# A change to a kernel

A Trainium2 kernel in raw Bass. Each change is traced through the code before it is run; then its result is given, and at the end why.

## The inputs

From the reference program:

~~~python
kernel_name = 'mk_dlrm_tower_d1_rec_r8_e1ff2c'
~~~

The reference program's inputs, by name, type and shape:

~~~text
r_bottom_mlp_out: float32 [512, 128]
ids: int32 [512, 27]
tbl_0: float32 [125000, 128]
tbl_1: float32 [12500, 128]
tbl_2: float32 [1000, 128]
tbl_3: float32 [1000, 128]
tbl_4: float32 [1250, 128]
tbl_5: float32 [1250, 128]
tbl_6: float32 [12500, 128]
tbl_7: float32 [12500, 128]
tbl_8: float32 [1250, 128]
tbl_9: float32 [12500, 128]
tbl_10: float32 [1000, 128]
tbl_11: float32 [1000, 128]
tbl_12: float32 [1000, 128]
tbl_13: float32 [12500, 128]
tbl_14: float32 [1000, 128]
tbl_15: float32 [1000, 128]
tbl_16: float32 [1250, 128]
tbl_17: float32 [1000, 128]
tbl_18: float32 [12500, 128]
tbl_19: float32 [1250, 128]
tbl_20: float32 [1000, 128]
tbl_21: float32 [1000, 128]
tbl_22: float32 [1250, 128]
tbl_23: float32 [12500, 128]
tbl_24: float32 [12500, 128]
tbl_25: float32 [1000, 128]
tbl_26: float32 [1000, 128]
W_top1: float32 [607, 512]
b_top1: float32 [512]
W_top2: float32 [512, 256]
b_top2: float32 [256]
W_top3: float32 [256, 1]
~~~

## The kernel

This version passes the check below. Parts that the changes do not touch are left out, as marked.

~~~python
from contextlib import ExitStack
from itertools import combinations
import concourse.bass as bass
from concourse import mybir
F32 = mybir.dt.float32
F16 = mybir.dt.float16
I16 = mybir.dt.int16
F32R = mybir.dt.float32r
I32 = mybir.dt.int32
ALU = mybir.AluOpType
ACT = mybir.ActivationFunctionType
# ... lines 12 to 20 stand in the diff
HALF = 4
# ... lines 22 to 33 stand in the diff
    tiles = 3
    extra = cols - 2 * tiles * PER_GRAM
    short = [extra + 1 + tiles * (PER_GRAM - 1 - r) for r in range(PER_GRAM)]
    long = [cols + 1 - tiles * (PER_GRAM - r) for r in range(PER_GRAM)]
# ... lines 38 to 40 left out
    assert extra >= 0 and cols < QUAD
    for r in range(PER_GRAM):
        assert free_row[r] >= long[r] + tiles - 1 and free_row[r] + short[r] + tiles - 1 <= QUAD - (r < PER_GRAM - 1)
    assert extra_row >= long[-1] + extra - 1
# ... lines 45 to 51 stand in the diff
            if f in one_hot:
                continue
            if runs and runs[-1][-1] == f - 1 and len(runs[-1]) < 4:
                runs[-1].append(f)
# ... lines 56 to 65 stand in the diff
    N1, N2 = w2.shape
    CHUNKS = B // P
    COLS = FEAT - 1
    TILES, EXTRA, SHORT, LONG, FREE_ROW, EXTRA_ROW = pair_slots(FEAT)
    STAGE = EXTRA + TILES
    GROUPS = P // PER_GRAM
# ... lines 72 to 112 stand in the diff
            return ctx.enter_context(nc.sbuf_tensor(name, shape, dt))
        def ps(name, shape):
            return ctx.enter_context(nc.psum_tensor(name, shape, F32))
        def sem(name):
# ... lines 117 to 125 stand in the diff
        rows = sb("rows", [P, 2, len(slot), D])
        ET = sb("ET", [P, CHUNKS, P // SIDE, QUAD, SIDE])
        Z = sb("Z", [P, 2, 2 * STAGE, P])
        W1Z = sb("W1Z", [P, TILES, N1])
        W1A_B = sb("W1A_B", [P, 2, N1])
# ... lines 131 to 135 left out
        warm = sb("warm", [P, P], F16)
# ... lines 137 to 139 left out
        y = sb("y", [P, CHUNKS])
        pT = [ps(f"pT{i}", [P, BANK]) for i in range(2)]
        pG = ps("pG", [P, BANKS * BANK])
        pH = ps("pH", [P, K1 * P])
# ... lines 144 to 151 stand in the diff
        tbl_half_in = sem("tbl_half_in")
        bot_in = sem("bot_in")
        w1ab_in = sem("w1ab_in")
        weights_in = sem("weights_in")
        w1z_in = sem("w1z_in")
        rows_in = [[sem(f"rows_in_{c}_{i}") for i in range(RUNS[c])] for c in range(CHUNKS)]
        ident_zero = sem("ident_zero")
        ident_done = sem("ident_done")
        row_i_done = sem("row_i_done")
        row_f_done = sem("row_f_done")
        high_done = sem("high_done")
        low_done = sem("low_done")
        hot_done = sem("hot_done")
        away_done = sem("away_done")
# ... lines 166 to 171 stand in the diff
        transposed = sem("transposed")
        et_act = sem("et_act")
        et_dve = sem("et_dve")
        grams = sem("grams")
        z_act = sem("z_act")
        z_dve = sem("z_dve")
        packed = [sem(f"packed_{c}") for c in range(CHUNKS)]
# ... lines 179 to 181 left out
        dense1 = sem("dense1")
        z_zeroed = sem("z_zeroed")
        ones_done = sem("ones_done")
# ... lines 185 to 189 left out
        block = ctx.enter_context(nc.Block())
        def mover(i):
            return (et_dve, et_act)[i % 2]
        def moved_until(c, i):
            return sum(len(range(i % 2, RUNS[b], 2)) for b in range(c)) + i // 2 + 1
        def transposed_until(c, i):
            return sum(RUNS[:c]) + i + 1
# ... lines 197 to 220 stand in the diff
            n = SHORT[r] + TILES - 1
            return eng.dma_start(Z[QUAD * r + FREE_ROW[r]:QUAD * r + FREE_ROW[r] + n, c % 2, STAGE + EXTRA:2 * STAGE, :],
                                 Z[QUAD * r:QUAD * r + n, c % 2, EXTRA:STAGE, :])
        def pack_extra(eng, c):
            at = P - QUAD
            return eng.dma_start(Z[at + EXTRA_ROW:at + EXTRA_ROW + EXTRA, c % 2, STAGE + EXTRA:STAGE + 2 * EXTRA, :],
                                 Z[at:at + EXTRA, c % 2, 0:EXTRA, :])
        @block.sync
        def _(sp):
            sp.dma_start(ids_sb[:, :], ids.rearrange("(p c) f -> p (c f)", c=CHUNKS)).then_inc(ids_in, 16)
            for g, members in enumerate(groups):
# ... lines 232 to 251 stand in the diff
            sp.dma_start(b2_sb[:, :], b2.rearrange("(a n) -> a n", a=1).to_broadcast([P, N2])).then_inc(weights_in, 16)
            sp.dma_start(W2S[:, :, :], w2.rearrange("(k p) n -> p k n", p=P)).then_inc(weights_in, 16)
            sp.dma_start(W3S[:, :], w3.rearrange("n a -> a n").to_broadcast([P, N2])).then_inc(weights_in, 16)
# ... lines 255 to 264 stand in the diff
        @block.gpsimd
        def _(pool):
# ... lines 267 to 273 stand in the diff
                    if c >= 2:
                        pool.wait_ge(transposed, transposed_until(c - 2, max(
                            j for j, before in enumerate(runs[c - 2]) if set(before) & set(run))))
# ... lines 277 to 281 left out
            pool.wait_ge(z_dve, UNITS_BY[LAST])
            pool.wait_ge(z_act, UNITS_BY[LAST])
            pack(pool, LAST, PER_GRAM - 1).then_inc(packed_pool, 16)
        def move_run(engine_copy, eng, c, i):
            eng.wait_ge(transposed, transposed_until(c, i))
            f0, n = runs[c][i][0], len(runs[c][i])
            engine_copy(ET[:, c, :, f0:f0 + n, :].rearrange("d q f a -> d f q a"),
# ... lines 289 to 296 stand in the diff
            at = g0 * PER_GRAM
            for s in (2 * half, 2 * half + 1):
# ... lines 299 to 345 stand in the diff
            make_high(0, 0)
            make_high(0, 1)
            one_hot_blocks(0, act_blocks[0])
            for g in range(FULL):
                if g + 1 < FULL:
                    make_high(g + 1, 0)
                if g:
# ... lines 353 to 366 stand in the diff
                half = K1 // 2
                for k in (0, half):
                    src = pH[:, k * P:(k + half) * P]
                    if c == LAST and k == half:
                        act.wait_ge(dense1, c + 2)
                        src = pH_last[:, 0:half * P]
                    nc.scalar.activation(H1T[:, k:k + half, :].rearrange("n k p -> n (k p)"),
                                         src, ACT.Relu).then_inc(h1_done, 1)
            def runs_of(c, first, end):
                for i in range(first, end):
                    if i % 2 == 1:
# ... lines 378 to 400 stand in the diff
            act.wait_ge(z_act, UNITS_BY[LAST])
            pack(nc.scalar, LAST, PER_GRAM // 2).then_inc(packed_act, 16)
            pack_extra(nc.scalar, LAST).then_inc(packed_act, 16)
            relu_h1(LAST)
        @block.vector
        def _(dve):
# ... lines 407 to 413 stand in the diff
            nc.vector.memset(ones[:, :], 1.0).then_inc(ones_done, 1)
            dve.wait_ge(row_f_done, 1)
# ... lines 416 to 440 stand in the diff
                    dve.wait_ge(weights_in, 3 * 16)
                if c:
                    dve.wait_ge(y_done, c)
                h2 = pF_last
                if c < LAST:
                    nc.vector.tensor_tensor(H2[:, :], pF[:, :], b2_sb[:, :], ALU.add).then_inc(h2_done, 1)
                    dve.wait_ge(h2_done, c + 1)
                    h2 = H2
                nc.vector.scalar_tensor_tensor(out=H2[:, :], in0=h2[:, :], scalar=0.0, in1=W3S[:, :],
                                               op0=ALU.max, op1=ALU.mult, accum_out=y[:, c:c + 1]).then_inc(y_done, 1)
            def runs_of(c, first, end):
# ... lines 452 to 474 stand in the diff
            for k in (0, K1 // 2):
                nc.vector.tensor_scalar(H1T[:, k:k + K1 // 2, :].rearrange("n k p -> n (k p)"), pH[:, k * P:(k + K1 // 2) * P],
                                        0.0, None, ALU.max).then_inc(h1_done, 1)
            dense3(LAST - 1)
            dense3(LAST)
        @block.tensor
        def _(pe):
            def free_pt(use):
                k = pt_order.index(use)
                if k >= 2:
                    before = pt_order[k - 2]
                    pe.wait_ge(mover(before[1]), moved_until(*before))
                return pT[k % 2]
            def transpose_run(c, i):
                pe.wait_ge(rows_in[c][i], 16 * len(runs[c][i]))
                bank = free_pt((c, i))
                for x, f in enumerate(runs[c][i]):
                    last = nc.tensor.transpose(bank[:, x * P:(x + 1) * P], rows[:, c % 2, slot[f], :], ident[:, :])
# ... lines 493 to 499 stand in the diff
                for k in range(K1):
                    if k % (K1 // 2) == 0:
                        pe.wait_ge(h1_done, 2 * c + k // (K1 // 2) + 1)
                    last = nc.tensor.matmul((pF if c < LAST else pF_last)[:, :], H1T[:, k, :], W2S[:, k, :],
                                            start=k == 0 and c < LAST, stop=k == K1 - 1)
                last.then_inc(dense2, 1)
            pe.wait_ge(warm_done, 1)
# ... lines 507 to 551 stand in the diff
                    if c == LAST and k >= K1 // 2:
                        bank, at, clears = pH_last, k - K1 // 2, k == K1 // 2
                    done = nc.tensor.matmul(bank[:, at * P:(at + 1) * P], weights[:, k * P:(k + 1) * P], acts,
                                            start=first and clears, stop=last, skip_group_check=True)
                return done
            def dense_layer1_bottom(c, units=range(K1)):
                if c:
                    pe.wait_ge(h1_done, 2 * c)
                else:
                    pe.wait_ge(bot_in, 16)
                    pe.wait_ge(w1ab_done, 1)
                if c == LAST and K1 - 1 in units:
                    pe.wait_ge(mover(spare_use[1]), moved_until(*spare_use))
                dense_layer1(c, W1A_B[:, 0, :], botT[:, c, :], units, first=True)
            def wait_banks(k):
                if unit_before(k) is not None:
                    pe.wait_ge(z_dve, unit_before(k) + 1)
                    pe.wait_ge(z_act, unit_before(k) + 1)
            def keep_warm(k):
                wait_banks(k)
                at = gram_units[k][3] * BANK
# ... lines 573 to 590 stand in the diff
                return dense_layer1(c, W1Z[:, t, :], Z[:, c % 2, STAGE + EXTRA + t, :], units, last=t == TILES - 1)
            def wait_packed(c):
                if c < LAST:
                    pe.wait_ge(packed[c], 16 * (PER_GRAM + 1))
                else:
# ... lines 596 to 662 stand in the diff
    from concourse.bass_utils import run_bass_kernel_spmd
    n_tables = sum(name.startswith("tbl_") for name in inputs)
    tables = [np.ascontiguousarray(inputs[f"tbl_{i}"]) for i in range(n_tables)]
# ... lines 666 to 673 left out
    tiles, extra, short, long, free_row, extra_row = pair_slots(feat)
    w1_tiles = np.zeros((P, tiles, n1), w1.dtype)
    def put(f, row, t):
        at = d + f * (f - 1) // 2
# ... lines 678 to 701 left out
~~~

## The check

Each version is built for the chip and then run in the instruction-level simulator with its race detector on. The run must end, and the outputs must be finite and agree with the reference within bounds. A version can fail by a data race, a semaphore race, a deadlock, NaN or inf, wrong values, a read of memory that it has not written, or a refusal by the build. The simulator fills memory that was never written with NaN and refuses most reads of bytes that still belong to an earlier tile.

## Change 1, to the kernel above

~~~diff
--- before.py
+++ after.py
@@ -12,9 +12,9 @@
 P = 128
 QUAD = 32
 PER_GRAM = P // QUAD
-N_ONE_HOT = 11
-N_LATE = 1
-LATE_FROM = 2
+N_PAIRED = 10
+N_SINGLE = 2
+N_LONG = 1
 WARM_UP = 72
 TABLE_RING = 3
 TABLE_K = 8
@@ -22,12 +22,14 @@
 QUARTER = 2
 HOT_RING = 5
 SPLIT_RING = 3
-ACT_BLOCKS = ((7,), (3, 7))
+LONG_K = 10
+ACT_SINGLE = ((7,), (7,), (3, 7))
+ACT_PAIR = ((7,), (3, 7))
 IN_FLIGHT = 2
 ONE_HOT_ROWS = 2048
 SIDE = 2
-TOGETHER = 1
-TOGETHER_LAST = 2
+RUNS_A_GROUP = 2
+FIRST_RUNS = 2
 KEEP_WARM = 8
 def pair_slots(feat):
     cols = feat - 1
@@ -45,7 +47,9 @@
     return tiles, extra, short, long, free_row, extra_row
 def plan_tables(vocab):
     least = min(vocab)
-    small = [f for f in range(len(vocab)) if vocab[f] == least and least % TABLE_K == 0 and least < ONE_HOT_ROWS]
+    assert least % TABLE_K == 0 and least * LONG_K // TABLE_K < ONE_HOT_ROWS
+    small = [f for f in range(len(vocab)) if vocab[f] == least]
+    longer = [f for f in range(len(vocab)) if vocab[f] * TABLE_K == least * LONG_K]
     def runs_without(one_hot):
         runs = []
         for f in range(len(vocab)):
@@ -56,10 +60,9 @@
             else:
                 runs.append([f])
         return runs
-    choices = [(fs, late) for fs in combinations(small, N_ONE_HOT)
-               for late in combinations([f for f in small if f not in fs], N_LATE)]
-    one_hot, late = min(choices, key=lambda c: len(runs_without(c[0])) + len(runs_without(c[0] + c[1])))
-    return one_hot, late, runs_without(one_hot), runs_without(one_hot + late)
+    choices = [(fs, long) for fs in combinations(small, N_SINGLE + N_PAIRED) for long in combinations(longer, N_LONG)]
+    one_hot, long = min(choices, key=lambda c: len(runs_without(c[0] + c[1])))
+    return one_hot[:N_SINGLE] + long + one_hot[N_SINGLE:], runs_without(one_hot + long)
 def dlrm_tower_kernel(nc, bottom_t, ids, ids_t, tables, w1_ab, w1_tiles, w2, b2, w3, out):
     B, FEAT = ids.shape
     D = bottom_t.shape[0]
@@ -72,41 +75,40 @@
     BANKS = 4
     BANK = 512
     K1 = N1 // P
-    one_hot, late, early_runs, late_runs = plan_tables([t.shape[0] for t in tables])
-    loaded = one_hot + late
+    loaded, without = plan_tables([t.shape[0] for t in tables])
     N_ALL = len(loaded)
-    LATE_COL = LATE_FROM * P
-    singles = 2 - N_ONE_HOT % 2
-    groups = [(n,) for n in range(singles)] + [(n, n + 1) for n in range(singles, N_ONE_HOT, 2)]
+    ALONE = N_SINGLE + N_LONG
+    groups = [(n,) for n in range(ALONE)] + [(n, n + 1) for n in range(ALONE, N_ALL, 2)]
     FULL = len(groups)
-    groups += [(n,) for n in range(N_ONE_HOT, N_ALL)]
-    act_blocks = [ACT_BLOCKS[g % 2] if g < FULL else () for g in range(len(groups))]
-    ACT_HOT_BY = [sum(map(len, act_blocks[:g + 1])) for g in range(len(groups))]
-    DVE_HOT_BY = [(g + 1) * TABLE_K - ACT_HOT_BY[g] for g in range(len(groups))]
-    LOW_BY = [2 * (g + 1) for g in range(len(groups))]
-    PAIRS_BY = [sum(len(of) > 1 for of in groups[:g + 1]) for g in range(len(groups))]
+    TP = tables[loaded[0]].shape[0] // TABLE_K
+    TP16 = TP // 16 * 16
+    blocks = [tables[loaded[of[0]]].shape[0] // TP for of in groups]
+    quarters = [blocks[g] // QUARTER for g in range(FULL)]
+    halves = [-(-blocks[g] // HALF) for g in range(FULL)]
+    QUARTERS_BY = [sum(quarters[:g + 1]) for g in range(FULL)]
+    HALVES_BY = [sum(halves[:g + 1]) for g in range(FULL)]
+    half_quarters = [QUARTERS_BY[g] - quarters[g] + min((h + 1) * HALF // QUARTER, quarters[g])
+                     for g in range(FULL) for h in range(halves[g])]
+    act_blocks = [ACT_SINGLE[g] if g < ALONE else ACT_PAIR[(g - ALONE) % 2] for g in range(FULL)]
+    ACT_HOT_BY = [sum(map(len, act_blocks[:g + 1])) for g in range(FULL)]
+    DVE_HOT_BY = [sum(blocks[:g + 1]) - ACT_HOT_BY[g] for g in range(FULL)]
+    PAIRS_BY = [sum(len(of) > 1 for of in groups[:g + 1]) for g in range(FULL)]
     LAST = CHUNKS - 1
-    together = [TOGETHER] * LAST + [TOGETHER_LAST]
     sizes = [[16, 16]] * CHUNKS
-    gram_units, banks_used = [], 0
+    gram_units = []
     for c in range(CHUNKS):
         for u, n in enumerate(sizes[c]):
-            banks = -(-n * QUAD * together[c] // BANK)
-            gram_units.append((c, sum(sizes[c][:u]), n, banks_used % BANKS, banks))
-            banks_used += banks
+            gram_units.append((c, sum(sizes[c][:u]), n, len(gram_units) % BANKS))
     UNITS_BY = [sum(len(sizes[b]) for b in range(c + 1)) for c in range(CHUNKS)]
-    runs = [list(early_runs if c < LATE_FROM else late_runs) for c in range(CHUNKS)]
+    runs = [list(without) for c in range(CHUNKS)]
     end_run = runs[LAST].pop()
     runs[LAST] += [end_run[:-1], end_run[-1:]]
     RUNS = [len(runs[c]) for c in range(CHUNKS)]
     LATE_RUNS = [2 * (c == LAST) for c in range(CHUNKS)]
-    BETWEEN = [4, 2, 0]
-    early_after = [1 + (i + 1) // 2 for i in range(RUNS[0])]
-    assert max(early_after) < FULL - 1
+    early = [(c, i) for c in range(2) for i in range(RUNS[c])]
+    early_in = [min(FIRST_RUNS + j // RUNS_A_GROUP, FULL - 1) for j in range(len(early))]
+    assert RUNS[0] % 2 == 0 and sum(g == FULL - 1 for g in early_in) <= RUNS_A_GROUP
     slot = {f: i for i, f in enumerate(f for run in runs[0] for f in run)}
-    TBL_ROWS = tables[one_hot[0]].shape[0]
-    TP = TBL_ROWS // TABLE_K
-    TP16 = TP // 16 * 16
     pt_order = [(c, i) for c in range(CHUNKS) for i in range(RUNS[c])]
     with ExitStack() as ctx:
         def sb(name, shape, dt=F32):
@@ -117,9 +119,9 @@
             return ctx.enter_context(nc.semaphore(name))
         ids_sb = sb("ids_sb", [P, CHUNKS * FEAT], I32)
         ids_b = sb("ids_b", [P, TABLE_RING, 2, B], I16)
-        row_i = sb("row_i", [P, TABLE_K], I32)
-        row_f = sb("row_f", [P, TABLE_K])
-        tbl = sb("tbl", [P, TABLE_RING, 2, TABLE_K, D])
+        row_i = sb("row_i", [P, TABLE_K + LONG_K], I32)
+        row_f = sb("row_f", [P, TABLE_K + LONG_K])
+        tbl = sb("tbl", [P, TABLE_RING, 2 * TABLE_K, D])
         high = sb("high", [P, SPLIT_RING, 2, HALF, D], F32R)
         low = sb("low", [P, SPLIT_RING, 2, HALF, D], F32R)
         hot = sb("hot", [P, HOT_RING, QUARTER, 2, B], F32R)
@@ -144,8 +146,7 @@
         pF = ps("pF", [P, N2])
         spare_use = (LAST, RUNS[LAST] - 2)
         pH_last = pT[pt_order.index(spare_use) % 2]
-        last_bank = gram_units[-len(sizes[LAST])][3] * BANK
-        pF_last = pG[:, last_bank:last_bank + N2]
+        pF_last = pT[1 - pt_order.index(spare_use) % 2][:, 0:N2]
         ids_in = sem("ids_in")
         tbl_in = [sem(f"tbl_in_{n}") for n in range(N_ALL)]
         ids_b_in = [sem(f"ids_b_in_{n}") for n in range(N_ALL)]
@@ -166,6 +167,7 @@
         hot_act_done = sem("hot_act_done")
         quarters_used = sem("quarters_used")
         first_looked_up = sem("first_looked_up")
+        end_moved = sem("end_moved")
         lookup_moved = sem("lookup_moved")
         pads_done = sem("pads_done")
         w1ab_done = sem("w1ab_done")
@@ -197,24 +199,30 @@
         def units_of(c):
             return range(UNITS_BY[c] - len(sizes[c]), UNITS_BY[c])
         def unit_before(k):
-            bank, banks = gram_units[k][3:]
-            return max((j for j in range(k) if gram_units[j][3] < bank + banks and bank < sum(gram_units[j][3:])), default=None)
-        def columns(g):
-            return slice(LATE_COL if g >= FULL else 0, B)
+            return k - BANKS if k >= BANKS else None
         def lookup_bank(g, m):
-            if g >= FULL:
-                return pF[:, 0:B - LATE_COL]
-            return pG[:, (g % 2 * 2 + m) * BANK:(g % 2 * 2 + m) * BANK + B]
-        def half_slot(g, h):
-            return (2 * g + h) % SPLIT_RING
-        def hot_slot(g, k):
-            return (TABLE_K // QUARTER * g + k // QUARTER) % HOT_RING
+            at = (g % 2 * 2 + m) * BANK
+            return pG[:, at:at + B]
+        def table_blocks(g, ks):
+            count = len(groups[g])
+            if count == 1:
+                return tbl[0:TP, g % TABLE_RING, ks, :]
+            return tbl[0:TP, g % TABLE_RING, :, :].rearrange("p (m k) d -> p m k d", m=count)[:, :, ks, :]
+        def half_blocks(part, g, h):
+            count, slot_of = len(groups[g]), (HALVES_BY[g] - halves[g] + h) % SPLIT_RING
+            n = min(HALF, blocks[g] - h * HALF)
+            return part[0:TP, slot_of, 0, 0:n, :] if count == 1 else part[0:TP, slot_of, 0:count, 0:n, :]
+        def hot_block(g, k):
+            q = (QUARTERS_BY[g] - quarters[g] + k // QUARTER) % HOT_RING
+            return hot[0:TP, q, k % QUARTER, 0:len(groups[g]), :]
+        def row_number(g, k):
+            return row_f[0:TP, TABLE_K * (blocks[g] > TABLE_K) + k:TABLE_K * (blocks[g] > TABLE_K) + k + 1]
         def wait_half_free(eng, g, h):
-            before = 2 * g + h - SPLIT_RING
+            before = HALVES_BY[g] - halves[g] + h - SPLIT_RING
             if before >= 0:
-                eng.wait_ge(quarters_used, HALF // QUARTER * (before + 1))
+                eng.wait_ge(quarters_used, half_quarters[before])
         def wait_hot_free(eng, g, k):
-            before = TABLE_K // QUARTER * g + k // QUARTER - HOT_RING
+            before = QUARTERS_BY[g] - quarters[g] + k // QUARTER - HOT_RING
             if before >= 0:
                 eng.wait_ge(quarters_used, before + 1)
         def pack(eng, c, r):
@@ -232,20 +240,20 @@
                 if g >= TABLE_RING:
                     sp.wait_ge(hot_done, DVE_HOT_BY[g - TABLE_RING])
                     sp.wait_ge(away_done, ACT_HOT_BY[g - TABLE_RING])
-                    sp.wait_ge(low_done, LOW_BY[g - TABLE_RING])
-                at = columns(g)
+                    sp.wait_ge(low_done, HALVES_BY[g - TABLE_RING])
                 for m, n in enumerate(members):
                     f = loaded[n]
-                    sp.dma_start(ids_b[:, g % TABLE_RING, m, at], ids_t[f:f + 1, at].to_broadcast([P, at.stop - at.start])
+                    sp.dma_start(ids_b[:, g % TABLE_RING, m, :], ids_t[f:f + 1, :].to_broadcast([P, B])
                                  ).then_inc(ids_b_in[n], 16)
                 for m, n in enumerate(members):
                     if g < TABLE_RING and n >= IN_FLIGHT:
                         sp.wait_ge(tbl_in[n - IN_FLIGHT], 32)
-                    t = tables[loaded[n]].rearrange("(p k) d -> p k d", k=TABLE_K)
-                    for ks in ((slice(0, HALF), slice(HALF, TABLE_K)) if n == 0 else (slice(0, TABLE_K),)):
+                    t = tables[loaded[n]].rearrange("(p k) d -> p k d", k=blocks[g])
+                    for ks in ((slice(0, HALF), slice(HALF, TABLE_K)) if n == 0 else (slice(0, blocks[g]),)):
                         landed = tbl_half_in if ks.stop < TABLE_K else tbl_in[n]
-                        sp.dma_start(tbl[0:TP16, g % TABLE_RING, m, ks, :], t[0:TP16, ks, :]).then_inc(landed, 16)
-                        sp.dma_start(tbl[TP16:TP, g % TABLE_RING, m, ks, :], t[TP16:TP, ks, :]).then_inc(landed, 16)
+                        to = slice(m * TABLE_K + ks.start, m * TABLE_K + ks.stop)
+                        sp.dma_start(tbl[0:TP16, g % TABLE_RING, to, :], t[0:TP16, ks, :]).then_inc(landed, 16)
+                        sp.dma_start(tbl[TP16:TP, g % TABLE_RING, to, :], t[TP16:TP, ks, :]).then_inc(landed, 16)
             sp.dma_start(W1A_B[:, :, :], w1_ab).then_inc(w1ab_in, 16)
             sp.dma_start(botT[:, :, :], bottom_t.rearrange("d (c p) -> d c p", c=CHUNKS)).then_inc(bot_in, 16)
             sp.dma_start(W1Z[:, :, :], w1_tiles).then_inc(w1z_in, 16)
@@ -255,10 +263,12 @@
             for c in range(CHUNKS):
                 sp.wait_ge(z_dve, UNITS_BY[c])
                 sp.wait_ge(z_act, UNITS_BY[c])
-                for r in range(PER_GRAM if c < LAST else PER_GRAM // 2):
+                for r in range(PER_GRAM if 0 < c < LAST else PER_GRAM // 2):
                     pack(sp, c, r).then_inc(packed[c], 16)
-                if c < LAST:
+                if 0 < c < LAST:
                     pack_extra(sp, c).then_inc(packed[c], 16)
+                if c == 0:
+                    pack(sp, c, PER_GRAM // 2).then_inc(packed[c], 16)
             sp.wait_ge(y_done, CHUNKS)
             sp.dma_start(out.rearrange("(p c) a -> p (c a)", c=CHUNKS), y[:, :]).then_inc(out_done, 16)
             sp.wait_ge(out_done, 16)
@@ -267,7 +277,8 @@
             pool.wait_ge(ident_zero, 1)
             pool.affine_select(out=ident[:, :], in_=ident[:, :], compare_op=ALU.not_equal, fill=1.0,
                                base=0, pattern=[[-1, P]], channel_multiplier=1).then_inc(ident_done, 1)
-            pool.iota(row_i[:, :], pattern=[[1, TABLE_K]], base=0, channel_multiplier=TABLE_K).then_inc(row_i_done, 1)
+            pool.iota(row_i[:, 0:TABLE_K], pattern=[[1, TABLE_K]], base=0, channel_multiplier=TABLE_K).then_inc(row_i_done, 1)
+            pool.iota(row_i[:, TABLE_K:], pattern=[[1, LONG_K]], base=0, channel_multiplier=LONG_K).then_inc(row_i_done, 1)
             pool.wait_ge(ids_in, 16)
             for c in range(CHUNKS):
                 for i, run in enumerate(runs[c]):
@@ -289,8 +300,7 @@
                         pT[pt_order.index((c, i)) % 2][:, 0:n * P].rearrange("d (f q a) -> d f q a", q=P // SIDE, a=SIDE)
                         ).then_inc(mover(i), 1)
         def move_gram(engine_copy, eng, k, half, moved):
-            c, g0, count, bank, _ = gram_units[k]
-            step = QUAD * together[c]
+            c, g0, count, bank = gram_units[k]
             eng.wait_ge(grams, k + 1)
             if c >= 2 and g0 == 0:
                 eng.wait_ge(dense1, c - 1)
@@ -299,47 +309,44 @@
                 for r in range(PER_GRAM):
                     n = TILES + EXTRA * (r == PER_GRAM - 1)
                     by = LONG[r] - SHORT[r]
-                    at_col = bank * BANK + COLS * (s % together[c]) + SHORT[r] + TILES - n - 1
+                    at_col = bank * BANK + SHORT[r] + TILES - n - 1
                     corner = pG[QUAD * s:QUAD * s + COLS, at_col:at_col + 1]
                     to = Z[QUAD * r:QUAD * r + COLS, c % 2, :, at:at + count * PER_GRAM
                            ].rearrange("m (g t) (j s a) -> m g t j s a", g=2, s=PER_GRAM, a=SIDE)
                     of = bass.AP(tensor=corner.tensor, offset=corner.offset,
-                                 ap=[corner.ap[0], [by, 2], [1, n], [SIDE * step, count // SIDE], [step, SIDE]])
+                                 ap=[corner.ap[0], [by, 2], [1, n], [SIDE * QUAD, count // SIDE], [QUAD, SIDE]])
                     last = engine_copy(to[:, :, STAGE - n:STAGE, :, s, :], of)
             last.then_inc(moved, 1)
         @block.scalar
         def _(act):
             def make_high(g, h):
                 wait_half_free(act, g, h)
-                ks = slice(h * HALF, (h + 1) * HALF)
                 for n in groups[g]:
                     act.wait_ge(tbl_half_in if n == 0 and h == 0 else tbl_in[n], 32)
-                count = len(groups[g])
-                nc.scalar.copy(high[0:TP, half_slot(g, h), 0:count, :, :], tbl[0:TP, g % TABLE_RING, 0:count, ks, :]
-                               ).then_inc(high_done, 1)
+                ks = slice(h * HALF, min((h + 1) * HALF, blocks[g]))
+                nc.scalar.copy(half_blocks(high, g, h), table_blocks(g, ks)).then_inc(high_done, 1)
             def one_hot_blocks(g, ks):
                 for n in groups[g]:
                     act.wait_ge(ids_b_in[n], 16)
                 if g == 0:
                     act.wait_ge(row_f_done, 1)
-                count = len(groups[g])
                 for k in ks:
                     made = ACT_HOT_BY[g] - len(act_blocks[g]) + act_blocks[g].index(k)
                     wait_hot_free(act, g, k)
-                    block = hot[0:TP, hot_slot(g, k), k % QUARTER, 0:count, :]
-                    nc.scalar.activation(block, ids_b[0:TP, g % TABLE_RING, 0:count, :], ACT.Abs, scale=-1.0,
-                                         bias=row_f[0:TP, k:k + 1]).then_inc(away_done, 1)
+                    nc.scalar.activation(hot_block(g, k), ids_b[0:TP, g % TABLE_RING, 0:len(groups[g]), :], ACT.Abs, scale=-1.0,
+                                         bias=row_number(g, k)).then_inc(away_done, 1)
                     act.wait_ge(away_done, made + 1)
-                    nc.scalar.activation(block, block, ACT.Relu, scale=-1.0, bias=1.0).then_inc(hot_act_done, 1)
+                    nc.scalar.activation(hot_block(g, k), hot_block(g, k), ACT.Relu, scale=-1.0, bias=1.0).then_inc(hot_act_done, 1)
             def move_lookup(g):
-                at = columns(g)
                 for m, n in enumerate(groups[g]):
+                    at = 0
                     if m + 1 < len(groups[g]):
                         act.wait_ge(first_looked_up, PAIRS_BY[g])
                     else:
-                        act.wait_ge(quarters_used, TABLE_K // QUARTER * (g + 1))
-                    nc.scalar.copy(ET[:, at.start // P:CHUNKS, :, loaded[n], :].rearrange("d c q a -> d (c q) a"),
-                                   lookup_bank(g, m).rearrange("d (q a) -> d q a", a=SIDE)).then_inc(lookup_moved, 1)
+                        act.wait_ge(quarters_used, QUARTERS_BY[g])
+                        at = int(g == FULL - 1)
+                    nc.scalar.copy(ET[:, at:CHUNKS, :, loaded[n], :].rearrange("d c q a -> d (c q) a"),
+                                   lookup_bank(g, m)[:, at * P:B].rearrange("d (q a) -> d q a", a=SIDE)).then_inc(lookup_moved, 1)
             def zero_pads():
                 nc.scalar.memzero(ET[:, :, :, FEAT:QUAD, :].rearrange("d c q f a -> d (c q) (f a)")).then_inc(pads_done, 1)
             zero_pads()
@@ -353,14 +360,12 @@
                     move_lookup(g - 1)
                 if g + 1 < FULL:
                     one_hot_blocks(g + 1, [k for k in act_blocks[g + 1] if k < HALF])
-                    make_high(g + 1, 1)
+                    for h in range(1, halves[g + 1]):
+                        make_high(g + 1, h)
                     one_hot_blocks(g + 1, [k for k in act_blocks[g + 1] if k >= HALF])
-                for i in range(RUNS[0]):
-                    if i % 2 == 1 and early_after[i] == g:
-                        move_run(nc.scalar.copy, act, 0, i)
-            if N_LATE > 0:
-                make_high(FULL, 0)
-                make_high(FULL, 1)
+                for j, (c, i) in enumerate(early):
+                    if i % 2 == 1 and early_in[j] == g:
+                        move_run(nc.scalar.copy, act, c, i)
             move_lookup(FULL - 1)
             def relu_h1(c):
                 act.wait_ge(dense1, c + 1)
@@ -378,23 +383,24 @@
                         move_run(nc.scalar.copy, act, c, i)
             act.wait_ge(z_zeroed, 1)
             act.wait_ge(ones_done, 1)
-            for c in range(LAST):
-                first, *others = units_of(c)
-                move_gram(nc.scalar.copy, act, first, 1, z_act)
-                if c == 0 and N_LATE > 0:
-                    move_lookup(FULL)
-                runs_of(c + 1, 0, BETWEEN[c])
-                if c:
-                    relu_h1(c - 1)
-                if c == 1 and N_LATE > 1:
-                    move_lookup(FULL + 1)
-                for k in others:
-                    move_gram(nc.scalar.copy, act, k, 1, z_act)
-                runs_of(c + 1, BETWEEN[c], RUNS[c + 1] - LATE_RUNS[c + 1])
-                if c == 0 and N_LATE > 1:
-                    make_high(FULL + 1, 0)
-                    make_high(FULL + 1, 1)
-                runs_of(c + 1, RUNS[c + 1] - LATE_RUNS[c + 1], RUNS[c + 1])
+            first, second = units_of(0)
+            move_gram(nc.scalar.copy, act, first, 1, z_act)
+            move_gram(nc.scalar.copy, act, second, 1, z_act)
+            act.wait_ge(z_dve, UNITS_BY[0])
+            act.wait_ge(z_act, UNITS_BY[0])
+            pack(nc.scalar, 0, PER_GRAM - 1).then_inc(packed[0], 16)
+            pack_extra(nc.scalar, 0).then_inc(packed[0], 16)
+            first, second = units_of(1)
+            move_gram(nc.scalar.copy, act, first, 1, z_act)
+            move_gram(nc.scalar.copy, act, second, 1, z_act)
+            move_run(nc.scalar.copy, act, 2, 1)
+            relu_h1(0)
+            runs_of(2, 2, RUNS[2])
+            first, second = units_of(2)
+            move_gram(nc.scalar.copy, act, first, 1, z_act)
+            relu_h1(1)
+            move_gram(nc.scalar.copy, act, second, 1, z_act)
+            runs_of(3, 0, RUNS[3])
             for k in units_of(LAST):
                 move_gram(nc.scalar.copy, act, k, 1, z_act)
             act.wait_ge(z_dve, UNITS_BY[LAST])
@@ -407,7 +413,7 @@
             nc.vector.memset(ident[:, :], 0.0).then_inc(ident_zero, 1)
             nc.vector.memset(warm[:, :], 0.0).then_inc(warm_done, 1)
             nc.vector.memset(Z[:, :, :, :], 0.0).then_inc(z_zeroed, 1)
-            dve.wait_ge(row_i_done, 1)
+            dve.wait_ge(row_i_done, 2)
             nc.vector.tensor_copy(row_f[:, :], row_i[:, :]).then_inc(row_f_done, 1)
             dve.wait_ge(z_zeroed, 1)
             nc.vector.memset(Z[0:QUAD, :, 2 * STAGE - 1, :], 1.0).then_inc(ones_done, 1)
@@ -416,25 +422,31 @@
             def prepare(g):
                 for n in groups[g]:
                     dve.wait_ge(ids_b_in[n], 16)
-                count = len(groups[g])
-                for k in range(TABLE_K):
-                    h = k // HALF
+                for k in range(blocks[g]):
                     if k not in act_blocks[g]:
                         wait_hot_free(dve, g, k)
-                        nc.vector.tensor_scalar(hot[0:TP, hot_slot(g, k), k % QUARTER, 0:count, columns(g)],
-                                                ids_b[0:TP, g % TABLE_RING, 0:count, columns(g)],
-                                                row_f[0:TP, k:k + 1], None, ALU.is_equal).then_inc(hot_done, 1)
+                        nc.vector.tensor_scalar(hot_block(g, k), ids_b[0:TP, g % TABLE_RING, 0:len(groups[g]), :],
+                                                row_number(g, k), None, ALU.is_equal).then_inc(hot_done, 1)
                     if k % HALF == 1:
+                        h = k // HALF
+                        ks = slice(h * HALF, min((h + 1) * HALF, blocks[g]))
                         wait_half_free(dve, g, h)
-                        dve.wait_ge(high_done, 2 * g + h + 1)
-                        nc.vector.tensor_tensor(low[0:TP, half_slot(g, h), 0:count, :, :],
-                                                tbl[0:TP, g % TABLE_RING, 0:count, h * HALF:(h + 1) * HALF, :],
-                                                high[0:TP, half_slot(g, h), 0:count, :, :], ALU.subtract).then_inc(low_done, 1)
+                        dve.wait_ge(high_done, HALVES_BY[g] - halves[g] + h + 1)
+                        nc.vector.tensor_tensor(half_blocks(low, g, h), table_blocks(g, ks), half_blocks(high, g, h),
+                                                ALU.subtract).then_inc(low_done, 1)
             for g in range(FULL):
                 prepare(g)
-                for i in range(RUNS[0]):
-                    if i % 2 == 0 and early_after[i] == g - 1:
-                        move_run(nc.vector.tensor_copy, dve, 0, i)
+                for j, (c, i) in enumerate(early):
+                    if i % 2 == 0 and early_in[j] == g - 1:
+                        move_run(nc.vector.tensor_copy, dve, c, i)
+            dve.wait_ge(w1ab_in, 16)
+            nc.vector.tensor_tensor(W1A_B[:, 0, :], W1A_B[:, 0, :], W1A_B[:, 1, :], ALU.add).then_inc(w1ab_done, 1)
+            for j, (c, i) in enumerate(early):
+                if i % 2 == 0 and early_in[j] == FULL - 1:
+                    move_run(nc.vector.tensor_copy, dve, c, i)
+            dve.wait_ge(quarters_used, QUARTERS_BY[FULL - 1])
+            nc.vector.tensor_copy(ET[:, 0, :, loaded[-1], :], lookup_bank(FULL - 1, 1)[:, 0:P].rearrange("d (q a) -> d q a", a=SIDE)
+                                  ).then_inc(end_moved, 1)
             def dense3(c):
                 dve.wait_ge(dense2, c + 1)
                 if c == 0:
@@ -452,23 +464,22 @@
                 for i in range(first, end):
                     if i % 2 == 0:
                         move_run(nc.vector.tensor_copy, dve, c, i)
-            if N_LATE > 0:
-                prepare(FULL)
-            for c in range(LAST):
-                first, *others = units_of(c)
-                move_gram(nc.vector.tensor_copy, dve, first, 0, z_dve)
-                runs_of(c + 1, 0, BETWEEN[c])
-                if c == 0:
-                    dve.wait_ge(w1ab_in, 16)
-                    nc.vector.tensor_tensor(W1A_B[:, 0, :], W1A_B[:, 0, :], W1A_B[:, 1, :], ALU.add).then_inc(w1ab_done, 1)
-                for k in others:
-                    move_gram(nc.vector.tensor_copy, dve, k, 0, z_dve)
-                runs_of(c + 1, BETWEEN[c], RUNS[c + 1] - LATE_RUNS[c + 1])
-                if c == 0 and N_LATE > 1:
-                    prepare(FULL + 1)
-                if c:
-                    dense3(c - 1)
-                runs_of(c + 1, RUNS[c + 1] - LATE_RUNS[c + 1], RUNS[c + 1])
+            first, second = units_of(0)
+            move_gram(nc.vector.tensor_copy, dve, first, 0, z_dve)
+            move_gram(nc.vector.tensor_copy, dve, second, 0, z_dve)
+            first, second = units_of(1)
+            move_gram(nc.vector.tensor_copy, dve, first, 0, z_dve)
+            move_run(nc.vector.tensor_copy, dve, 2, 0)
+            move_gram(nc.vector.tensor_copy, dve, second, 0, z_dve)
+            runs_of(2, 1, RUNS[2])
+            dense3(0)
+            first, second = units_of(2)
+            move_gram(nc.vector.tensor_copy, dve, first, 0, z_dve)
+            move_run(nc.vector.tensor_copy, dve, 3, 0)
+            move_gram(nc.vector.tensor_copy, dve, second, 0, z_dve)
+            runs_of(3, 1, RUNS[3] - LATE_RUNS[3])
+            dense3(1)
+            runs_of(3, RUNS[3] - LATE_RUNS[3], RUNS[3])
             for k in units_of(LAST):
                 move_gram(nc.vector.tensor_copy, dve, k, 0, z_dve)
             dve.wait_ge(dense1, LAST)
@@ -493,7 +504,6 @@
                 last.then_inc(transposed, 1)
             def dense_layer2(c):
                 if c == 0:
-                    pe.wait_ge(lookup_moved, N_ALL)
                     pe.wait_ge(weights_in, 3 * 16)
                 if 0 < c < LAST:
                     pe.wait_ge(h2_done, c)
@@ -507,45 +517,49 @@
             for x in range(WARM_UP):
                 nc.tensor.matmul(pF[:, 0:P], warm[:, :], warm[:, :], start=True, stop=True)
             def look_up(g):
-                if 2 <= g < FULL:
+                if g >= 2:
                     pe.wait_ge(lookup_moved, groups[g - 2][-1] + 1)
-                elif g > FULL:
-                    pe.wait_ge(lookup_moved, groups[g - 1][-1] + 1)
                 members = range(len(groups[g]))
                 def products(part, m, ks):
                     for k in ks:
                         h = k // HALF
                         if part is high:
                             if k % HALF == 0 and m == 0:
-                                pe.wait_ge(high_done, 2 * g + h + 1)
+                                pe.wait_ge(high_done, HALVES_BY[g] - halves[g] + h + 1)
                             if m == 0 and k in act_blocks[g]:
                                 pe.wait_ge(hot_act_done, ACT_HOT_BY[g] - len(act_blocks[g]) + act_blocks[g].index(k) + 1)
                             elif m == 0:
-                                pe.wait_ge(hot_done, DVE_HOT_BY[g] - sum(j >= k and j not in act_blocks[g] for j in range(TABLE_K)) + 1)
+                                pe.wait_ge(hot_done, DVE_HOT_BY[g] - sum(j >= k and j not in act_blocks[g] for j in range(blocks[g])) + 1)
                         elif k % HALF == 0 and m == 0:
-                            pe.wait_ge(low_done, LOW_BY[g] - 1 + h)
-                        done = nc.tensor.matmul(lookup_bank(g, m), part[0:TP, half_slot(g, h), m, k % HALF, :],
-                                                hot[0:TP, hot_slot(g, k), k % QUARTER, m, columns(g)],
-                                                start=part is high and k == 0, stop=part is low and k == TABLE_K - 1)
+                            pe.wait_ge(low_done, HALVES_BY[g] - halves[g] + h + 1)
+                        weights = half_blocks(part, g, h)
+                        done = nc.tensor.matmul(lookup_bank(g, m), weights[:, m, k % HALF, :] if len(members) > 1 else weights[:, k % HALF, :],
+                                                hot_block(g, k)[:, m, :], start=part is high and k == 0,
+                                                stop=part is low and k == blocks[g] - 1)
                     return done
-                for first in range(0, TABLE_K - QUARTER, QUARTER):
+                for first in range(0, blocks[g] - QUARTER, QUARTER):
                     ks = range(first, first + QUARTER)
                     for m in members:
                         products(high, m, ks)
                     for m in members:
                         done = products(low, m, ks)
                     done.then_inc(quarters_used, 1)
-                ks = range(TABLE_K - QUARTER, TABLE_K)
+                    if g == FULL - 1 and first == QUARTER:
+                        transpose_early(g)
+                ks = range(blocks[g] - QUARTER, blocks[g])
                 for m in members:
                     products(high, m, ks)
                     done = products(low, m, ks)
                     done.then_inc(quarters_used if m == members[-1] else first_looked_up, 1)
+            def transpose_early(g):
+                for j, (c, i) in enumerate(early):
+                    if early_in[j] == g:
+                        transpose_run(c, i)
             pe.wait_ge(ident_done, 1)
             for g in range(FULL):
                 look_up(g)
-                for i in range(RUNS[0]):
-                    if early_after[i] == g:
-                        transpose_run(0, i)
+                if g < FULL - 1:
+                    transpose_early(g)
             def dense_layer1(c, weights, acts, units=range(K1), first=False, last=False):
                 for k in units:
                     bank, at, clears = pH, k, k == 0
@@ -573,18 +587,14 @@
                 for x in range(KEEP_WARM):
                     nc.tensor.matmul(pG[:, at:at + P], warm[:, :], warm[:, :], start=True, stop=True)
             def gram_unit(k):
-                c, g0, count, bank, _ = gram_units[k]
-                step = QUAD * together[c]
-                rows_out = step - QUAD + COLS
+                c, g0, count, bank = gram_units[k]
                 wait_banks(k)
                 for j in range(count):
                     q0 = (g0 + j) // SIDE * PER_GRAM
                     four = ET[:, c, q0:q0 + PER_GRAM, :, (g0 + j) % SIDE]
-                    at = bank * BANK + j * step
-                    for s in range(0, PER_GRAM, together[c]):
-                        some = four[:, s:s + together[c]]
-                        last = nc.tensor.matmul(pG[QUAD * s:QUAD * s + rows_out, at:at + together[c] * COLS],
-                                                some.rearrange("d s f -> d (s f)")[:, 0:rows_out], some[:, :, 1:FEAT],
+                    at = bank * BANK + j * QUAD
+                    for s in range(PER_GRAM):
+                        last = nc.tensor.matmul(pG[QUAD * s:QUAD * s + COLS, at:at + COLS], four[:, s, 0:COLS], four[:, s, 1:FEAT],
                                                 start=True, stop=True, tile_position=(0, QUAD * s))
                 last.then_inc(grams, 1)
             def pair_tile(c, t, units=range(K1)):
@@ -596,67 +606,74 @@
                     pe.wait_ge(packed[c], 16 * (PER_GRAM // 2))
                     pe.wait_ge(packed_act, 2 * 16)
                     pe.wait_ge(packed_pool, 16)
+            def wait_runs(c):
+                for i in range(RUNS[c] - 2, RUNS[c]):
+                    pe.wait_ge(mover(i), moved_until(c, i))
+            def pairs(c, tiles=range(TILES)):
+                for t in tiles:
+                    done = pair_tile(c, t)
+                if TILES - 1 in tiles:
+                    done.then_inc(dense1, 1)
+            def stay_busy():
+                for x in range(KEEP_WARM):
+                    nc.tensor.matmul(pF[:, 0:P], warm[:, :], warm[:, :], start=True, stop=True)
             pe.wait_ge(pads_done, 1)
-            pe.wait_ge(lookup_moved, N_ONE_HOT)
-            for c in range(LAST):
-                if c:
-                    keep_warm(units_of(c)[0])
-                for i in range(max(RUNS[c] - 2, 0), RUNS[c]):
-                    pe.wait_ge(mover(i), moved_until(c, i))
-                waiting = list(range(RUNS[c + 1] - LATE_RUNS[c + 1]))
-                def next_run(until):
-                    if waiting and waiting[0] < until:
-                        transpose_run(c + 1, waiting.pop(0))
-                first, *others = units_of(c)
-                gram_unit(first)
-                next_run(BETWEEN[c])
-                if c == 0 and N_LATE > 0:
-                    look_up(FULL)
-                if c:
-                    wait_packed(c - 1)
-                    if c == 1:
-                        pe.wait_ge(ones_done, 1)
-                        pe.wait_ge(w1z_in, 16)
-                    for t in range(TILES):
-                        next_run(BETWEEN[c])
-                        done = pair_tile(c - 1, t)
-                    done.then_inc(dense1, 1)
-                while waiting and waiting[0] < BETWEEN[c]:
-                    next_run(BETWEEN[c])
-                if c == 1 and N_LATE > 1:
-                    look_up(FULL + 1)
-                for k in others:
-                    gram_unit(k)
-                next_run(len(RUNS) * P)
-                if c:
-                    next_run(len(RUNS) * P)
-                    dense_layer2(c - 1)
-                dense_layer1_bottom(c)
-                while waiting:
-                    next_run(len(RUNS) * P)
-                for i in range(RUNS[c + 1] - LATE_RUNS[c + 1], RUNS[c + 1]):
-                    transpose_run(c + 1, i)
-            keep_warm(units_of(LAST)[0])
-            for i in range(RUNS[LAST] - 2, RUNS[LAST]):
-                pe.wait_ge(mover(i), moved_until(LAST, i))
-            for k in units_of(LAST):
-                gram_unit(k)
-            wait_packed(LAST - 1)
-            for t in range(TILES):
-                done = pair_tile(LAST - 1, t)
-            done.then_inc(dense1, 1)
+            pe.wait_ge(lookup_moved, N_ALL - 1)
+            pe.wait_ge(end_moved, 1)
+            wait_runs(0)
+            first, second = units_of(0)
+            gram_unit(first)
+            dense_layer1_bottom(0)
+            gram_unit(second)
+            pe.wait_ge(lookup_moved, N_ALL)
+            wait_runs(1)
+            first, second = units_of(1)
+            gram_unit(first)
+            transpose_run(2, 0)
+            gram_unit(second)
+            transpose_run(2, 1)
+            stay_busy()
+            pe.wait_ge(ones_done, 1)
+            pe.wait_ge(w1z_in, 16)
+            wait_packed(0)
+            pairs(0)
+            transpose_run(2, 2)
+            transpose_run(2, 3)
+            dense_layer2(0)
+            dense_layer1_bottom(1)
+            for i in range(4, RUNS[2]):
+                transpose_run(2, i)
+            first, second = units_of(2)
+            keep_warm(first)
+            wait_runs(2)
+            gram_unit(first)
+            wait_packed(1)
+            pairs(1)
+            transpose_run(3, 0)
+            gram_unit(second)
+            transpose_run(3, 1)
+            dense_layer2(1)
+            dense_layer1_bottom(2)
+            for i in range(2, RUNS[3]):
+                transpose_run(3, i)
+            first, second = units_of(3)
+            keep_warm(first)
+            wait_runs(3)
+            gram_unit(first)
+            wait_packed(2)
+            pairs(2, [0])
+            gram_unit(second)
+            pairs(2, range(1, TILES))
             pe.wait_ge(ones_done, 2)
-            pe.wait_ge(z_dve, units_of(LAST)[0] + 1)
-            pe.wait_ge(z_act, units_of(LAST)[0] + 1)
             nc.tensor.matmul(pF_last[:, :], ones[0:1, :], b2_sb[0:1, :], start=True, stop=False)
-            dense_layer1_bottom(LAST)
-            dense_layer2(LAST - 1)
-            wait_packed(LAST)
+            dense_layer1_bottom(3)
+            dense_layer2(2)
+            wait_packed(3)
             for units in (range(K1 // 2), range(K1 // 2, K1)):
                 for t in range(TILES):
-                    done = pair_tile(LAST, t, units)
+                    done = pair_tile(3, t, units)
                 done.then_inc(dense1, 1)
-            dense_layer2(LAST)
+            dense_layer2(3)
 def kernel(**inputs):
     import numpy as np
     import concourse.bacc as bacc
~~~

### Trace

**Step 1. Hunks in order.**
- Constants: 2 single, 1 long (10 blocks) and 10 paired tables. The late table goes.
- `plan_tables` returns `loaded` and one run list. Groups, `blocks`, `quarters`, `halves`, `half_quarters` and `early` are new.
- `row_i`/`row_f` have 18 columns and `tbl` has a flat 16-block axis. `pF_last` moves from pG to a pT bank.
- New semaphore `end_moved`. Ring helpers are rewritten with cumulative counts.
- SP: table and id loads; `pack` of chunk 0 is split with ACT. Pool: two iotas.
- `move_gram` loses `together`. ACT, DVE: new high/low/hot code and a fixed main order. DVE moves part of the last lookup.
- PE: `look_up` with variable blocks, early transposes for c=0 and c=1, a fixed main order, `stay_busy`.

**Step 2. Groups.** `ALONE`=3, so groups are (0),(1),(2),(3,4)…(11,12) and `FULL`=8. Group 2 is the long table. Blocks are 8,8,10,8…; quarters 4,4,5,4…; halves 2,2,3,2…. `QUARTERS_BY` is 4,8,13,17…; `HALVES_BY` is 2,4,7,9…. The input list prints the vocabularies: twelve tables have 1000 rows and six have 1250, so the asserts hold and a `longer` table exists.

**Step 3. Is the long table's layout sound?** TP is least/8, and `longer` satisfies vocab*8 = least*10, so "(p k)" with k=10 gives p=TP. The destination is `tbl[..., 0:10, :]`, inside 16. The second iota gives 10p+k in columns 8..17, and `row_number` starts at 8 for 10 blocks. Both iotas increment `row_i_done`, and DVE waits for 2. Table 0 splits at 4 with `blocks[0]`=8, so all eight blocks land.

**Step 4. High/low ring.** Half indices are 0,1 | 2,3 | 4,5,6 | 7,8. `half_quarters` is 2,4 | 6,8 | 10,12,13 | 15,17. `make_high(2,2)` is index 6, needs index 3 free, and waits `quarters_used`>=8. That is the end of `look_up(1)`, whose block 7 ACT made one iteration earlier, so it closes. Index 9 waits 13, the short last half. DVE emits low at k%4==1: k=1,5,9, hence three lows for group 2, and its slice 8:10 matches n=2. PE waits `low_done` >= 4+h+1, the matching value.

**Step 5. Hot ring.** Group 2, k=8 is quarter 12, slot 2; its predecessor is quarter 7, wait 8. Group 7's last quarter is index 32, predecessor 27, wait 28, reached before `look_up(7)` ends at 33. ACT makes block 3 before `make_high(g,1)` and block 7 after it, as PE consumes them. Each in-place Relu follows a wait on its own `away_done`.

**Step 6. Table and id reuse.** Group 5 takes slot 2 after `hot_done`, `away_done` and `low_done`>=7. Low reads tbl and itself waits for high, so all readers are covered.

**Step 7. Early transposes: do they stall?** Runs go two to a group from g=2. For g<7, PE transposes after `look_up(g)`; DVE moves its run after `prepare(g+1)`, ACT in iteration g. `prepare(g+1)` needs at most quarters of group g, already used. For g=7 the transposes sit after quarter 1, with 31 quarters used, beyond the 28 needed by `prepare(7)`. DVE can then free its pT bank. `RUNS[0]` even keeps each mover on the bank of its parity. Order over (c,i) stays as in `pt_order`, so `transposed_until` holds. The c=0 and c=1 rows are in separate buffers.

**Step 8. The last lookup.** Group 7 uses banks 2 and 3. ACT copies bank 2 whole, then `[:, at * P:B]` of bank 3 with at=1, columns 128..511, into ET chunks 1 to 3. DVE copies columns 0..127 of bank 3 into chunk 0. Both wait `quarters_used` >= 33, so no write is in flight, and the ET bytes are disjoint. Are the PSUM accesses ordered with each other? No line orders them. By the Trainium skill's PSUM page, ScalarE and VectorE reads of one bank and quadrant at once raise a collision on silicon, reads included. The grams avoid that by splitting s into different quadrants; this pair does not. The bytes are disjoint reads, so an ordinary memory-race rule finds nothing. Whether the simulator reports a read-read bank overlap is not shown.

**Step 9. Gram readiness.** Unit 0 waits `lookup_moved`>=12, `end_moved`>=1, `pads_done` and both movers of chunk 0. Units 0 and 1 use banks 0 and 1, from which group 6 was moved before count 12. Unit 2 waits for 13, which with `end_moved` clears bank 3 for unit 3. Unit 4 and later wait for unit k-4 on both movers.

**Step 10. `packed[0]`.** SP sends r=0,1 and then r=2, 48. ACT sends r=3 and extra, 32. The only wait is for 80, the full total, so mixing queues leaves no ambiguous threshold. ACT waits both `z_dve` and `z_act` at 2 before its DMAs.

**Step 11. Main order.** PE transposes (2,0),(2,1), then pairs(0), then (2,2),(2,3). (2,2) needs DVE's move of (2,0), placed before unit 3. (2,3) needs ACT's move of (2,1), before `relu_h1(0)`. `dense_layer2(0)` needs that relu, released by pairs(0). DVE's `dense3(0)` follows the c=2 runs, whose transposes need only earlier moves. For c=3, `dense3(1)` waits `dense2`>=2, issued before (3,2); DVE's last runs come afterwards. ACT performs unit 4, `relu_h1(1)`, unit 5, then runs; PE issues pairs(1) before unit 5. No cycle appears.

**Step 12. Shared buffers.** `h1_done` reaches 2, 4 (ACT), 6 (DVE), and each bottom layer waits for 2c before reusing pH. Each relu that overwrites H1T waits `dense1`, issued after the previous `dense_layer2`. Z half 0 is rewritten at c=2 only after `dense1`>=1. `stay_busy` writes pF before `dense_layer2(0)`, when nobody reads it. The removed pF wait served the removed late lookup.

**Step 13. `pF_last`.** The last two runs occupy the two pT banks. `pH_last` takes that of run R-2 and `pF_last` that of run R-1. `wait_runs(3)` waits for both moves, so the removed z waits are not missed. The bias matmul starts the bank and `dense_layer2(3)` accumulates with start False; `pH_last` clears a different bank.

**Step 14. Forecast.** Every count and every write-read pair closes. The riskiest new access is DVE's read of bank 3 beside ACT's. Its data dependency is closed by `dve.wait_ge(quarters_used, QUARTERS_BY[FULL - 1])`, and only a read-read bank rule in the detector would fail it. A pass is expected, with B as the main alternative.

Verdict before the run: it passes the check (chance of passing: 77 in 100).

### Result

The version failed with a data race.

~~~text
PsumBankConflict: PSUM bank conflict (core 0): Activation READ(pG) and the earlier DVE READ(pG) both use PSUM bank 5, partitions 0-31, and nothing orders them: the earlier instruction is DVE instruction #86 and engine Activation is only synchronized with DVE instructions through #83.
Prior Instruction I-797 : DVE TensorCopy wait:S[quarters_used]>=33 out=[dt.float32@ET_set+52:[[16384, 128], [64, 64], [1, 2]]] in=[dt.float32@pG_set+1536:[[2048, 128], [1, 128]]]  update:S[end_moved]++1
Current Instruction I-502 : ACT TensorCopy wait:S[quarters_used]>=33 out=[dt.float32@ET_set+4148:[[16384, 128], [64, 192], [1, 2]]] in=[dt.float32@pG_set+1664:[[2048, 128], [1, 384]]]  update:S[lookup_moved]++1
~~~

## Trying a fix

Step 8 found it: PSUM bank 5 is bank 3 of pG, where DVE #86 (I-797) reads from column 1536 and ACT (I-502) from 1664. Both wait only for `quarters_used`>=33. ACT must also wait for `end_moved`; DVE's copy then still comes first.

~~~diff
--- before.py
+++ after.py
@@ -346,4 +346,6 @@
                         act.wait_ge(quarters_used, QUARTERS_BY[g])
                         at = int(g == FULL - 1)
+                        if at:
+                            act.wait_ge(end_moved, 1)
                     nc.scalar.copy(ET[:, at:CHUNKS, :, loaded[n], :].rearrange("d c q a -> d (c q) a"),
                                    lookup_bank(g, m)[:, at * P:B].rearrange("d (q a) -> d q a", a=SIDE)).then_inc(lookup_moved, 1)
~~~

The added wait puts ACT's bank 3 read after DVE's. A cycle is the new risk: DVE's copy needs `w1ab_in`, its early moves and 33 quarters, and ACT has issued everything those need before this wait, including its own early moves. `move_gram` splits quadrants and `move_run` splits banks, so no other printed pair shows this slip. A second fault in the long rewritten order could still appear. Chance of passing: 85 in 100.

The patched version passed the check.

The run confirms that the added wait passes the check and closes no cycle; the patched version was not run on a chip. It cures the fault: ACT's read of bank 3 now follows DVE's. The split between the engines stays, and `end_moved` does not come to depend on ACT's last copy. Given up is the overlap of the two reads of that bank, which the rule forbids anyway. ACT's last copy now also waits for what stands before DVE's copy, such as `w1ab_in` and DVE's early moves.

## Why change 1 failed

The deciding rule is in the message and the Trainium skill's PSUM page: two engines must not use one bank and quadrant at once, reads against reads and disjoint columns included. A shared wait on PE's products orders each read after the writes, not one read against the other. Before the change ACT alone emptied every lookup bank, through `move_lookup`.

On a chip (not run), overlapping reads raise `PSUM_COLLISION` and mostly return wrong data. The common wait makes overlap plausible.

The trace in hindsight. Step 8 found the exact pair and wrote "No line orders them", then set it aside with "an ordinary memory-race rule finds nothing". It left open whether the simulator reports such a pair, and the forecast then favoured a detector that works by bytes and exempts reads. The check's text does not say whether a data race covers a PSUM bank conflict, but the PSUM rule cited in the same step counts reads against reads. That was enough to make the data race the likelier forecast.

Step 14 named the pair again as the riskiest new access and said that only a read-read bank rule would fail it. It still expected a pass, although its closed write-read pairs say nothing about two reads.

The recounted values 33 quarters, 12 and 13 lookup moves, and the wait of 28 in step 5 are right. The patched version leaves all of them as they were.

To carry over. When a change splits the evacuation of one PSUM bank between ScalarE and VectorE, look for something that orders the two engines' reads against each other, directly or through other waits. A shared wait on the producer and disjoint columns do not separate them; different quadrants, different banks or an ordering do.
